# Cross-engine semaphore waits of the fused windowed cross-attention and mixture-of-experts FFN kernel: Pool start-up, SP's reload of the expanded Q and V buffers, and the expert output hand-off

A Trainium2 kernel in raw Bass, reviewed for correctness before it was run.

## The reference

~~~python
import numpy as np
import jax
import jax.numpy as jnp
def _softmax(x, axis=-1):
    return jax.nn.softmax(x, axis=axis)
def _gelu(x):
    return jax.nn.gelu(x, approximate=True)
def _silu(x):
    return jax.nn.silu(x)
def _sigmoid(x):
    return jax.nn.sigmoid(x)
def _layernorm(x, axis=-1, eps=1e-05):
    m = jnp.mean(x, axis=axis, keepdims=True)
    v = jnp.var(x, axis=axis, keepdims=True)
    return (x - m) / jnp.sqrt(v + eps)
def _scatter_add(tgt, idx, src, axis=0):
    return tgt.at[idx].add(src)
def _segment_sum(src, seg, n):
    return jax.ops.segment_sum(src, seg, n)
kernel_name = 'mk_xattn_ffn_d1_seqx_r8_5b2e82'
def setup_inputs(seed: int=0):
    np.random.seed(seed)
    _w = jnp.asarray
    def _rec_inputs():
        import jax
        import jax.numpy as jnp
        _rk = jax.random.key(seed)
        x = 7.22e-05 + 1 * jax.random.normal(jax.random.fold_in(_rk, 1), (16, 128, 128), jnp.float32)
        _lenS = 128 - jax.random.randint(jax.random.fold_in(_rk, 7), (16,), 0, max(1, 128 // 4) + 1, jnp.int32)
        _lenS2 = 128 - jax.random.randint(jax.random.fold_in(_rk, 8), (16,), 0, max(1, 128 // 4) + 1, jnp.int32)
        _ctx_1024P = jax.random.normal(jax.random.fold_in(_rk, 11), (16, 16, 128), jnp.float32)
        _ctx_1024c = jax.random.dirichlet(jax.random.fold_in(_rk, 511), 0.3 * jnp.ones((16,), jnp.float32), (16, 128))
        _ctx_1024t = jnp.einsum('bsk,bkd->bsd', _ctx_1024c, _ctx_1024P)
        _ctx_1024t = _ctx_1024t * jax.lax.rsqrt(jnp.mean(jnp.square(_ctx_1024t)) + 1e-12) * 0.953939
        ctx_1024 = 4.13588e-05 + 0.999923 * (_ctx_1024t + 0.3 * jax.random.normal(jax.random.fold_in(_rk, 611), (16, 128, 128), jnp.float32))
        return (x, ctx_1024)
    x, ctx_1024 = _rec_inputs()
    def _L0_xattn_setup():
        import jax, jax.numpy as jnp
        import numpy as np
        B, S, D, H, W = (2, 512, 128, 16, 16)
        HD = D // H
        key = jax.random.key(seed)
        ks = jax.random.split(key, 10)
        std = 0.02
        mk_w = lambda k: jax.random.normal(k, (D, D), jnp.float32) * std
        mk_b = lambda k: jax.random.normal(k, (D,), jnp.float32) * std
        return {'query': jax.random.normal(ks[0], (B, S, D), jnp.float32), 'kv': jax.random.normal(ks[1], (B, S, D), jnp.float32), 'Wq': mk_w(ks[2]), 'bq': mk_b(ks[3]), 'Wk': mk_w(ks[4]), 'bk': mk_b(ks[5]), 'Wv': mk_w(ks[6]), 'bv': mk_b(ks[7]), 'Wo': mk_w(ks[8]), 'bo': mk_b(ks[9]), 'is_causal': 1}
    _L0_xattn_all = _L0_xattn_setup()
    _L0_xattn_in = {k: v for k, v in _L0_xattn_all.items() if k in ('Wq', 'bq', 'Wk', 'bk', 'Wv', 'bv', 'Wo', 'bo')}
    del _L0_xattn_all
    def _L0_ffn_setup():
        import jax, jax.numpy as jnp
        import numpy as np
        B, S, D, H, E, K = (4, 256, 128, 512, 4, 2)
        key = jax.random.key(seed)
        ks = jax.random.split(key, 7)
        s1 = 1.0 / np.sqrt(D)
        s2 = 1.0 / np.sqrt(H)
        return {'x': jax.random.normal(ks[0], (B, S, D), jnp.float32), 'w1': jax.random.uniform(ks[1], (E, D, H), jnp.float32, -s1, s1), 'b1': jax.random.uniform(ks[2], (E, H), jnp.float32, -s1, s1), 'w2': jax.random.uniform(ks[3], (E, H, D), jnp.float32, -s2, s2), 'b2': jax.random.uniform(ks[4], (E, D), jnp.float32, -s2, s2), 'wr': jax.random.uniform(ks[5], (D, E), jnp.float32, -s1, s1), 'br': jax.random.uniform(ks[6], (E,), jnp.float32, -s1, s1)}
    _L0_ffn_all = _L0_ffn_setup()
    _L0_ffn_in = {k: v for k, v in _L0_ffn_all.items() if k in ('w1', 'b1', 'w2', 'b2', 'wr', 'br')}
    del _L0_ffn_all
    return {'x': x, 'ctx_1024': ctx_1024, 'L0_xattn_Wq': _L0_xattn_in['Wq'], 'L0_xattn_bq': _L0_xattn_in['bq'], 'L0_xattn_Wk': _L0_xattn_in['Wk'], 'L0_xattn_bk': _L0_xattn_in['bk'], 'L0_xattn_Wv': _L0_xattn_in['Wv'], 'L0_xattn_bv': _L0_xattn_in['bv'], 'L0_xattn_Wo': _L0_xattn_in['Wo'], 'L0_xattn_bo': _L0_xattn_in['bo'], 'L0_ffn_w1': _L0_ffn_in['w1'], 'L0_ffn_b1': _L0_ffn_in['b1'], 'L0_ffn_w2': _L0_ffn_in['w2'], 'L0_ffn_b2': _L0_ffn_in['b2'], 'L0_ffn_wr': _L0_ffn_in['wr'], 'L0_ffn_br': _L0_ffn_in['br']}
def reference(x, ctx_1024, L0_xattn_Wq, L0_xattn_bq, L0_xattn_Wk, L0_xattn_bk, L0_xattn_Wv, L0_xattn_bv, L0_xattn_Wo, L0_xattn_bo, L0_ffn_w1, L0_ffn_b1, L0_ffn_w2, L0_ffn_b2, L0_ffn_wr, L0_ffn_br):
    import jax
    import jax.numpy as jnp
    def _L0_xattn_ref(query, kv, Wq, bq, Wk, bk, Wv, bv, Wo, bo, is_causal):
        import jax, jax.numpy as jnp
        import numpy as np
        B, S, D, H, W = (2, 512, 128, 16, 16)
        HD = D // H
        b, s, d = query.shape
        def split_heads(x):
            return x.reshape(b, s, H, HD).transpose(0, 2, 1, 3)
        Q = split_heads(query @ Wq.T + bq)
        K = split_heads(kv @ Wk.T + bk)
        V = split_heads(kv @ Wv.T + bv)
        pad = W - 1
        Kp = jnp.pad(K, ((0, 0), (0, 0), (pad, 0), (0, 0)))
        Vp = jnp.pad(V, ((0, 0), (0, 0), (pad, 0), (0, 0)))
        idx = jnp.arange(s)[:, None] + jnp.arange(W)[None, :]
        Kw = Kp[:, :, idx]
        Vw = Vp[:, :, idx]
        scores = jnp.einsum('bhsd,bhswd->bhsw', Q, Kw) / np.sqrt(HD).astype(np.float32)
        if is_causal:
            mask = jnp.arange(W)[None, :] <= jnp.arange(s)[:, None]
            scores = jnp.where(mask[None, None], scores, -jnp.inf)
        attn = jax.nn.softmax(scores, axis=-1)
        out = jnp.einsum('bhsw,bhswd->bhsd', attn, Vw)
        out = out.transpose(0, 2, 1, 3).reshape(b, s, d)
        return out @ Wo.T + bo
    def _L0_ffn_ref(x, w1, b1, w2, b2, wr, br):
        import jax, jax.numpy as jnp
        import numpy as np
        B, S, D, H, E, K = (4, 256, 128, 512, 4, 2)
        Bx, Sx, Dx = x.shape
        xf = x.reshape(-1, Dx)
        logits = xf @ wr + br
        topk_vals, topk_idx = jax.lax.top_k(logits, K)
        gates = jax.nn.softmax(topk_vals, axis=-1)
        h = jax.nn.gelu(jnp.einsum('nd,edh->enh', xf, w1) + b1[:, None, :], approximate=False)
        y = jnp.einsum('enh,ehd->end', h, w2) + b2[:, None, :]
        c = jnp.einsum('eh,ehd->ed', jax.nn.gelu(b1, approximate=False), w2) + b2
        c_sum = c.sum(axis=0)
        yt = jnp.transpose(y, (1, 0, 2))
        y_sel = jnp.take_along_axis(yt, topk_idx[:, :, None], axis=1)
        c_sel = c[topk_idx]
        out = jnp.einsum('nk,nkd->nd', gates, y_sel - c_sel + c_sum[None, None, :])
        return out.reshape(Bx, Sx, Dx)
    x = x + _L0_xattn_ref(_layernorm(x, axis=-1), ctx_1024, L0_xattn_Wq, L0_xattn_bq, L0_xattn_Wk, L0_xattn_bk, L0_xattn_Wv, L0_xattn_bv, L0_xattn_Wo, L0_xattn_bo, 1)
    x = x + _L0_ffn_ref(_layernorm(x, axis=-1), L0_ffn_w1, L0_ffn_b1, L0_ffn_w2, L0_ffn_b2, L0_ffn_wr, L0_ffn_br)
    return x
_drawn_inputs = setup_inputs
def setup_inputs(seed=0):
    import zlib
    import numpy as np
    out = dict(_drawn_inputs(seed))
    spreads = {}
    factors = {'L0_xattn_Wq': 8.0,
     'L0_xattn_bq': 64.0,
     'L0_xattn_Wk': 8.0,
     'L0_xattn_bk': 64.0,
     'L0_xattn_bv': 8.0}
    for name, (base, spread) in spreads.items():
        noise = np.random.default_rng([zlib.crc32(name.encode()), seed]).standard_normal(out[name].shape)
        drawn = base * np.exp(spread * noise) if base else spread * noise
        out[name] = jnp.asarray(drawn.astype(out[name].dtype))
    for name, factor in factors.items():
        out[name] = (out[name] * factor).astype(out[name].dtype)
    return out
~~~

## The kernel before

This version failed with a data race:

~~~text
RaceCondition: Single-core race (core 0)
READ(neg_half) without proper synchronization with prior op WRITE(neg_half) which is Pool instruction #8, but this READ is only synchronized with Pool instructions through #4.
Prior Instruction I-115 :  PL Memset out=[dt.float32@neg_half_set:[[4, 128], [1, 4]]] mode=Const constant=3204448256 
Current Instruction I-129 :  PL TensorTensor wait:S[var_ready]>=R[Pool_tmp_126] out=[dt.float32@rstd_set:[[4, 128], [1, 4]]] in=[dt.float32@veps_set:[[4, 128], [1, 4]], dt.float32@neg_half_set:[[4, 128], [1, 4]]] op=AluOpType.pow  update:S[rstd_ready]++1
~~~

~~~python
import concourse.bass as bass
from concourse import mybir
from contextlib import ExitStack
B, S, D = 16, 128, 128
H, HD, W = 16, 8, 16
E, F = 4, 512
P = 128
EPS = 1e-5
CB = 4
CT = CB * S
CHUNKS = B // CB
QB = 16
KW = 2 * QB
NQB = S // QB
QUADS = NQB // 4
SP_ = QB + S
HG = H // 2
NC = 4
VW = 2 * HD + 1
HC = F // P
NK = E * HC
HRING = 8
FRING = 4
def xattn_ffn_kernel(nc, x, ctxT, wqkvo, w1, w2, pcols, wr, consts, out):
    fp32 = mybir.dt.float32
    f32r = mybir.dt.float32r
    bf16 = mybir.dt.bfloat16
    ALU = mybir.AluOpType
    ACT = mybir.ActivationFunctionType
    X = mybir.AxisListType.X
    with ExitStack() as stack:
        def sb(name, shape, dt=fp32):
            return stack.enter_context(nc.sbuf_tensor(name, shape, dt))
        def sem(name):
            return stack.enter_context(nc.semaphore(name))
        wa = sb("wa", [P, 4, D])
        wa_hi, wa_lo = sb("wa_hi", [P, 4, D], f32r), sb("wa_lo", [P, 4, D], f32r)
        w2_raw = sb("w2_raw", [P, NK * P])
        h_f = sb("h_f", [P, FRING, CT])
        w1_raw = h_f[:, :, :].rearrange("p r t -> p (r t)")
        w1_hi, w1_lo = sb("w1_hi", [P, NK, P], f32r), sb("w1_lo", [P, NK, P], f32r)
        w2_hi, w2_lo = sb("w2_hi", [P, NK, P], f32r), sb("w2_lo", [P, NK, P], f32r)
        cols = sb("cols", [P, 28])
        wr_raw, wr_hi, wr_lo = sb("wr_raw", [P, E]), sb("wr_hi", [P, E], f32r), sb("wr_lo", [P, E], f32r)
        cst = sb("cst", [P, 128 + 2 + 16 + 128 + 512])
        ident = cst[:, 0:128]
        first_head, second_head = cst[:, 128:129], cst[:, 129:130]
        lower = cst[:, 130:146].rearrange("p (e j) -> p e j", e=E)
        mask_l, mask_r = sb("mask_l", [KW, P], bf16), sb("mask_r", [KW, CT], bf16)
        bq, bk, bv, bo = (cols[:, i:i + 1] for i in range(4))
        b1c, b2c, brc = cols[:, 4:20], cols[:, 20:24], cols[0:E, 24:25]
        neg_half = sb("neg_half", [P, CB])
        gelu_b1 = sb("gelu_b1", [P, NK])
        csum, kappa = sb("csum", [P, 2]), sb("kappa", [P, E])
        x_all = sb("x_all", [P, B, D])
        ctx = sb("ctx", [P, CT])
        fence = sb("fence", [P, 2])
        stats, mv = sb("stats", [P, CB, 6]), sb("mv", [P, CB, 2])
        veps, rstd = sb("veps", [P, CB]), sb("rstd", [P, CB])
        xn = sb("xn", [P, CB, D])
        xt_hi, xt_lo = sb("xt_hi", [P, CT], f32r), sb("xt_lo", [P, CT], f32r)
        ct_hi, ct_lo = sb("ct_hi", [P, CT], f32r), sb("ct_lo", [P, CT], f32r)
        qT = sb("qT", [P, CT])
        q_exp = sb("q_exp", [P, H, CT])
        kT, vT = sb("kT", [P, CB, SP_]), sb("vT", [P, CB, SP_])
        v_diag = sb("v_diag", [P, CB * NQB, 2, VW])
        v_exp = sb("v_exp", [P, NC, CB * NQB, 2, VW])
        sT = sb("sT", [P, CT])
        smax = sb("smax", [P, 16])
        shifted, p_exp, pT = sb("shifted", [P, CT]), sb("p_exp", [P, CT]), sb("pT", [P, CT])
        rden = sb("rden", [P, 16])
        att = sb("att", [P, 2 * D])
        half = sb("half", [P, S])
        aT = sb("aT", [P, CT])
        at_hi, at_lo = sb("at_hi", [P, CT], f32r), sb("at_lo", [P, CT], f32r)
        oT = sb("oT", [P, CT])
        x1 = sb("x1", [P, CB, D])
        x2_hi, x2_lo = sb("x2_hi", [P, CT], f32r), sb("x2_lo", [P, CT], f32r)
        lgT = sb("lgT", [P, CT])
        lg, lgs, lge = sb("lg", [P, CB, E]), sb("lgs", [P, CB, E]), sb("lge", [P, CB, E])
        lmax = sb("lmax", [P, CB])
        gt, eq = sb("gt", [P, CB, E, E]), sb("eq", [P, CB, E, E])
        rank, gsel = sb("rank", [P, CB, E]), sb("gsel", [P, CB, E])
        gsum, gate = sb("gsum", [P, CB]), sb("gate", [P, CB, E])
        h_hi, h_lo = sb("h_hi", [P, HRING, CT], f32r), sb("h_lo", [P, HRING, CT], f32r)
        yT = sb("yT", [P, CT])
        banks = [stack.enter_context(nc.psum_tensor(f"bank{i}", [P, 512], fp32)) for i in range(8)]
        gen0, gen1, ps_s, ps_t, ps_o, h0, h1, ps_y = banks
        ps_h = [h0, h1]
        ld_attn, ld_x, ld_ctx, ld_w1, ld_w2 = (sem(n) for n in ("ld_attn", "ld_x", "ld_ctx", "ld_w1", "ld_w2"))
        zeroed, wa_split, w1_split, w2_split = (sem(n) for n in ("zeroed", "wa_split", "w1_split", "w2_split"))
        wa_hi_ready, w1_hi_ready, w2_hi_ready = (sem(n) for n in ("wa_hi_ready", "w1_hi_ready", "w2_hi_ready"))
        gelu_b1_ready, d_psum, kappa_ready = (sem(n) for n in ("gelu_b1_ready", "d_psum", "kappa_ready"))
        dve_chain, pool_chain = sem("dve_chain"), sem("pool_chain")
        var_ready, rstd_ready, xn_ready, xT_psum = (sem(n) for n in ("var_ready", "rstd_ready", "xn_ready", "xT_psum"))
        xhi_ready, xlo_ready, chi_ready, clo_ready = (sem(n) for n in ("xhi_ready", "xlo_ready", "chi_ready", "clo_ready"))
        q_psum, k_psum, v_psum = (sem(n) for n in ("q_psum", "k_psum", "v_psum"))
        qT_ready, kT_ready, vT_ready = (sem(n) for n in ("qT_ready", "kT_ready", "vT_ready"))
        qexp_loaded, vdiag_ready, vexp_loaded = (sem(n) for n in ("qexp_loaded", "vdiag_ready", "vexp_loaded"))
        s_psum, sT_ready, sc_psum, shifted_ready = (sem(n) for n in ("s_psum", "sT_ready", "sc_psum", "shifted_ready"))
        p_ready, pT_ready, o_psum, att_ready = (sem(n) for n in ("p_ready", "pT_ready", "o_psum", "att_ready"))
        at_psum, half_ready, aT_ready = (sem(n) for n in ("at_psum", "half_ready", "aT_ready"))
        ahi_ready, alo_ready, proj_psum, oT_ready, back_psum = (
            sem(n) for n in ("ahi_ready", "alo_ready", "proj_psum", "oT_ready", "back_psum"))
        lgT_psum, lgT_ready, lg_psum, lgs_ready, lge_ready, gate_ready = (
            sem(n) for n in ("lgT_psum", "lgT_ready", "lg_psum", "lgs_ready", "lge_ready", "gate_ready"))
        h_psum, h_ready, hhi_ready, hlo_ready, h_used = (
            sem(n) for n in ("h_psum", "h_ready", "hhi_ready", "hlo_ready", "h_used"))
        y_psum, yT_ready, yt_psum, y_added, out_stored = (
            sem(n) for n in ("y_psum", "yT_ready", "yt_psum", "y_added", "out_stored"))
        block = stack.enter_context(nc.Block())
        @block.sync
        def _(sp):
            sp.dma_start(cst[:, :], consts).then_inc(ld_attn, 16)
            sp.dma_start(cols[:, :], pcols).then_inc(ld_attn, 16)
            sp.dma_start(wr_raw[:, :], wr).then_inc(ld_attn, 16)
            sp.dma_start(wa[:, :, :], wqkvo).then_inc(ld_attn, 16)
            sp.dma_start(x_all[:, :, :], x.rearrange("b s d -> s b d")).then_inc(ld_x, 16)
            sp.dma_start(w1_raw[:, :], w1).then_inc(ld_w1, 16)
            sp.dma_start(w2_raw[:, :], w2).then_inc(ld_w2, 16)
            sp.wait_ge(zeroed, 1)
            with sp.Fori(0, CHUNKS) as c:
                done_batches, done_heads, experts = sp.snap(c * CB), sp.snap(c + 1), sp.snap(c * E + E)
                sp.wait_ge(clo_ready, c)
                sp.dma_start(ctx[:, :], ctxT[:, bass.ds(c * CT, CT)]).then_inc(ld_ctx, 16)
                sp.wait_ge(qT_ready, done_heads)
                sp.wait_ge(s_psum, done_batches)
                for h in range(H):
                    sp.dma_start(q_exp[HD * h:HD * (h + 1), h, :], qT[HD * h:HD * (h + 1), :]).then_inc(qexp_loaded, 16)
                sp.wait_ge(vdiag_ready, done_heads)
                sp.wait_ge(o_psum, done_batches)
                for q in range(NC):
                    sp.dma_start(v_exp[32 * q:32 * (q + 1), q, :, :, :],
                                 v_diag[32 * q:32 * (q + 1), :, :, :]).then_inc(vexp_loaded, 16)
                sp.wait_ge(y_added, experts)
                sp.dma_start(out[bass.ds(c * CB, CB), :, :].rearrange("b s d -> s b d"), x1[:, :, :]).then_inc(out_stored, 16)
            sp.wait_ge(out_stored, CHUNKS * 16)
        @block.gpsimd
        def _(pool):
            nc.gpsimd.memset(kT[:, :, 0:QB], 0.0)
            nc.gpsimd.memset(vT[:, :, 0:QB], 0.0)
            nc.gpsimd.memset(lgT[:, :], 0.0)
            nc.gpsimd.memset(neg_half[:, :], -0.5)
            nc.gpsimd.memset(v_diag[:, :, :, :], 1.0)
            nc.gpsimd.memset(q_exp[:, :, :], 0.0)
            nc.gpsimd.memset(v_exp[:, :, :, :, :], 0.0).then_inc(zeroed, 1)
            def inverse_deviation(n):
                pool.wait_ge(var_ready, n + 1)
                nc.gpsimd.tensor_tensor(rstd[:, :], veps[:, :], neg_half[:, :], ALU.pow).then_inc(rstd_ready, 1)
            with pool.Fori(0, CHUNKS) as c:
                inverse_deviation(c * 2)
                pool.wait_ge(chi_ready, c + 1)
                nc.gpsimd.tensor_tensor(ct_lo[:, :], ctx[:, :], ct_hi[:, :].bitcast(fp32), ALU.subtract).then_inc(clo_ready, 1)
                inverse_deviation(c * 2 + 1)
        @block.scalar
        def _(act):
            Id = ACT.Identity
            act.wait_ge(ld_attn, 64)
            nc.scalar.activation(wa_hi[:, :, :], wa[:, :, :], ACT.Copy)
            nc.scalar.activation(wr_hi[:, :], wr_raw[:, :], ACT.Copy)
            nc.scalar.activation(mask_l[:, :], cst[0:KW, 146:274], ACT.Copy)
            nc.scalar.activation(mask_r[:, :], cst[0:KW, 274:786], ACT.Copy)
            nc.scalar.activation(gelu_b1[:, :], b1c, ACT.Gelu).then_inc(wa_hi_ready, 1)
            act.wait_ge(ld_w1, 16)
            nc.scalar.activation(w1_hi[:, :, :].rearrange("p k m -> p (k m)"), w1_raw[:, :], ACT.Copy).then_inc(w1_hi_ready, 1)
            act.wait_ge(ld_w2, 16)
            nc.scalar.activation(w2_hi[:, :, :].rearrange("p k m -> p (k m)"), w2_raw[:, :], ACT.Copy).then_inc(w2_hi_ready, 1)
            act.wait_ge(zeroed, 1)
            def split_x(n, bank, hi, free):
                act.wait_ge(xT_psum, n + 1)
                nc.scalar.activation(hi[:, :], bank[:, :], ACT.Copy).then_inc(xhi_ready, 1)
            def project_in(c):
                act.wait_ge(ld_ctx, c * 16 + 16)
                act.wait_ge(v_psum, c)
                nc.scalar.activation(ct_hi[:, :], ctx[:, :], ACT.Copy).then_inc(chi_ready, 1)
                split_x(c * 2, gen0, xt_hi, None)
                act.wait_ge(q_psum, c + 1)
                act.wait_ge(qexp_loaded, c * 16 * H)
                nc.scalar.activation(qT[:, :], gen1[:, :], Id, bias=bq).then_inc(qT_ready, 1)
                act.wait_ge(k_psum, c + 1)
                nc.scalar.activation(kT[:, :, QB:SP_], gen0[:, :].rearrange("p (b s) -> p b s", b=CB), Id,
                                     bias=bk).then_inc(kT_ready, 1)
                act.wait_ge(v_psum, c + 1)
                nc.scalar.activation(vT[:, :, QB:SP_], gen1[:, :].rearrange("p (b s) -> p b s", b=CB), Id,
                                     bias=bv).then_inc(vT_ready, 1)
            def scores_out(n):
                act.wait_ge(s_psum, n + 1)
                act.wait_ge(sc_psum, n)
                nc.scalar.activation(sT[:, :], ps_s[:, :], ACT.Copy).then_inc(sT_ready, 1)
            def exponent(n):
                act.wait_ge(shifted_ready, n + 1)
                act.wait_ge(pT_ready, n)
                nc.scalar.activation(p_exp[:, :], shifted[:, :], ACT.Exp, scale=float(HD) ** -0.5).then_inc(p_ready, 1)
            def first_half(n):
                act.wait_ge(at_psum, n + 1)
                act.wait_ge(aT_ready, n)
                nc.scalar.activation(half[:, :].rearrange("p (g q) -> p g q", q=QB),
                                     ps_t[:, 0:2 * S].rearrange("p (g i q) -> p g i q", i=2, q=QB)[:, :, 0, :],
                                     ACT.Copy, scale=first_head).then_inc(half_ready, 1)
            def project_out(c):
                act.wait_ge(aT_ready, c * CB + CB)
                nc.scalar.activation(at_hi[:, :], aT[:, :], ACT.Copy).then_inc(ahi_ready, 1)
                act.wait_ge(proj_psum, c + 1)
                nc.scalar.activation(oT[:, :], gen0[:, :], Id, bias=bo).then_inc(oT_ready, 1)
                split_x(c * 2 + 1, gen0, x2_hi, None)
                act.wait_ge(lgT_psum, c + 1)
                nc.scalar.activation(lgT[0:E, :], gen1[0:E, :], Id, bias=brc).then_inc(lgT_ready, 1)
                act.wait_ge(lgs_ready, c + 1)
                nc.scalar.activation(lge[:, :, :], lgs[:, :, :], ACT.Exp).then_inc(lge_ready, 1)
            def hidden(c, k):
                act.wait_ge(h_psum, c * NK + k + 1)
                act.wait_ge(hlo_ready, c * NK + max(k + 1 - FRING, 0))
                nc.scalar.activation(h_f[:, k % FRING, :], ps_h[k % 2][:, :], ACT.Gelu,
                                     bias=b1c[:, k:k + 1]).then_inc(h_ready, 1)
                act.wait_ge(h_ready, c * NK + k + 1)
                act.wait_ge(h_used, c * NK + max(k + 1 - HRING, 0))
                nc.scalar.activation(h_hi[:, k % HRING, :], h_f[:, k % FRING, :], ACT.Copy).then_inc(hhi_ready, 1)
            def expert_out(c, e):
                act.wait_ge(y_psum, c * E + e + 1)
                act.wait_ge(yt_psum, c * E + e)
                nc.scalar.activation(yT[:, :], ps_y[:, :], Id, bias=kappa[:, e:e + 1]).then_inc(yT_ready, 1)
            act.wait_ge(kappa_ready, 1)
            with act.Fori(0, CHUNKS) as c:
                project_in(c)
                for b in range(CB):
                    n = c * CB + b
                    scores_out(n)
                    exponent(n)
                    first_half(n)
                project_out(c)
                for k in range(NK):
                    hidden(c, k)
                    if k % HC == HC - 1 and k >= HC:
                        expert_out(c, k // HC - 1)
                expert_out(c, E - 1)
        @block.vector
        def _(dve):
            V = nc.vector
            dve.wait_ge(wa_hi_ready, 1)
            V.tensor_tensor(wa_lo[:, :, :], wa[:, :, :], wa_hi[:, :, :].bitcast(fp32), ALU.subtract)
            V.tensor_tensor(wr_lo[:, :], wr_raw[:, :], wr_hi[:, :].bitcast(fp32), ALU.subtract).then_inc(wa_split, 1)
            dve.wait_ge(w1_hi_ready, 1)
            V.tensor_tensor(w1_lo[:, :, :].rearrange("p k m -> p (k m)"), w1_raw[:, :],
                            w1_hi[:, :, :].rearrange("p k m -> p (k m)").bitcast(fp32), ALU.subtract).then_inc(w1_split, 1)
            dve.wait_ge(w2_hi_ready, 1)
            V.tensor_tensor(w2_lo[:, :, :].rearrange("p k m -> p (k m)"), w2_raw[:, :],
                            w2_hi[:, :, :].rearrange("p k m -> p (k m)").bitcast(fp32), ALU.subtract).then_inc(w2_split, 1)
            dve.wait_ge(d_psum, 1)
            V.tensor_reduce(csum[:, 0:1], ps_y[:, 0:E], X, ALU.add)
            V.tensor_reduce(csum[:, 1:2], b2c, X, ALU.add).then_inc(dve_chain, 1)
            dve.wait_ge(dve_chain, 1)
            V.tensor_tensor(csum[:, 0:1], csum[:, 0:1], csum[:, 1:2], ALU.add).then_inc(dve_chain, 1)
            dve.wait_ge(dve_chain, 2)
            V.tensor_scalar(kappa[:, :], ps_y[:, 0:E], -1.0, csum[:, 0:1], ALU.mult, ALU.add).then_inc(kappa_ready, 1)
            dve.wait_ge(kappa_ready, 1)
            dve.wait_ge(ld_x, 16)
            SETUP = 2
            LN_LINKS, BATCH_LINKS, GATE_LINKS = 2, 2, 9
            LINKS = LN_LINKS + CB * BATCH_LINKS + 1 + LN_LINKS + GATE_LINKS
            def link(ins, value):
                ins.then_inc(dve_chain, 1)
                dve.wait_ge(dve_chain, value)
            def layer_norm(n, src, at):
                for b in range(CB):
                    last = V.bn_stats(stats[:, b, :], src[b])
                link(last, at + 1)
                V.memset(fence[:, 0:1], 0.0)
                for b in range(CB):
                    last = V.bn_aggr(mv[:, b, :], stats[:, b, :])
                link(last, at + 2)
                V.tensor_scalar(veps[:, :], mv[:, :, 1], EPS, None, ALU.add).then_inc(var_ready, 1)
                dve.wait_ge(rstd_ready, n + 1)
                dve.wait_ge(xT_psum, n)
                for b in range(CB):
                    last = V.tensor_scalar(xn[:, b, :], src[b], mv[:, b, 0:1], rstd[:, b:b + 1],
                                           ALU.subtract, ALU.mult)
                last.then_inc(xn_ready, 1)
            def values_in(c):
                dve.wait_ge(vT_ready, c + 1)
                dve.wait_ge(vexp_loaded, c * 16 * NC)
                for b in range(CB):
                    last = V.transpose(v_diag[:, b * NQB:(b + 1) * NQB, :, 0:2 * HD], windows(vT, b))
                last.then_inc(vdiag_ready, 1)
            def windows(t, b):
                a = t[:, b, 0:KW]
                return bass.AP(a.tensor, a.offset, [list(a.ap[0]), [QB, NQB], [1, KW]])
            def split_lo(n, bank, hi, lo):
                dve.wait_ge(xhi_ready, n + 1)
                V.tensor_tensor(lo[:, :], bank[:, :], hi[:, :].bitcast(fp32), ALU.subtract).then_inc(xlo_ready, 1)
            def softmax(n, at):
                dve.wait_ge(sc_psum, n + 1)
                blocks = ps_t[:, :].rearrange("p (g k) -> p g k", k=KW)
                link(V.tensor_reduce(smax[:, :], blocks, X, ALU.max), at + 1)
                dve.wait_ge(p_ready, n)
                V.tensor_tensor(shifted[:, :].rearrange("p (g k) -> p g k", k=KW), blocks,
                                smax[:, :, None].to_broadcast([P, 16, KW]), ALU.subtract).then_inc(shifted_ready, 1)
            def probabilities(n):
                dve.wait_ge(p_ready, n + 1)
                dve.wait_ge(o_psum, n)
                V.transpose(pT[:, :], p_exp[:, :]).then_inc(pT_ready, 1)
            def normalize(n, at):
                dve.wait_ge(o_psum, n + 1)
                o = ps_o[:, 0:16 * VW].rearrange("p (g v) -> p g v", v=VW)
                link(V.reciprocal(rden[:, :], o[:, :, 2 * HD]), at + 1)
                dve.wait_ge(at_psum, n)
                V.tensor_tensor(att[:, :].rearrange("p (g v) -> p g v", v=2 * HD), o[:, :, 0:2 * HD],
                                rden[:, :, None].to_broadcast([P, 16, 2 * HD]), ALU.mult).then_inc(att_ready, 1)
            def second_half(n, b):
                dve.wait_ge(half_ready, n + 1)
                V.scalar_tensor_tensor(aT[:, b * S:(b + 1) * S].rearrange("p (g q) -> p g q", q=QB),
                                       ps_t[:, 0:2 * S].rearrange("p (g i q) -> p g i q", i=2, q=QB)[:, :, 1, :],
                                       second_head, half[:, :].rearrange("p (g q) -> p g q", q=QB),
                                       ALU.mult, ALU.add).then_inc(aT_ready, 1)
            def gates(c, at):
                dve.wait_ge(lg_psum, c + 1)
                link(V.tensor_copy(lg[:, :, :], gen0[:, :].rearrange("p (b e) -> p b e", b=CB)[:, :, 0:E]), at + 1)
                link(V.tensor_reduce(lmax[:, :], lg[:, :, :], X, ALU.max), at + 2)
                V.tensor_tensor(lgs[:, :, :], lg[:, :, :], lmax[:, :, None].to_broadcast([P, CB, E]),
                                ALU.subtract).then_inc(lgs_ready, 1)
                others = lg[:, :, None, :].to_broadcast([P, CB, E, E])
                own = lg[:, :, :, None].to_broadcast([P, CB, E, E])
                V.tensor_tensor(gt[:, :, :, :], others, own, ALU.is_gt)
                link(V.tensor_tensor(eq[:, :, :, :], others, own, ALU.is_equal), at + 3)
                link(V.tensor_tensor(eq[:, :, :, :], eq[:, :, :, :], lower[:, None, :, :].to_broadcast([P, CB, E, E]),
                                     ALU.mult), at + 4)
                link(V.tensor_tensor(gt[:, :, :, :], gt[:, :, :, :], eq[:, :, :, :], ALU.add), at + 5)
                link(V.tensor_reduce(rank[:, :, :], gt[:, :, :, :], X, ALU.add), at + 6)
                dve.wait_ge(lge_ready, c + 1)
                link(V.scalar_tensor_tensor(gsel[:, :, :], rank[:, :, :], 2.0, lge[:, :, :], ALU.is_lt, ALU.mult), at + 7)
                link(V.tensor_reduce(gsum[:, :], gsel[:, :, :], X, ALU.add), at + 8)
                link(V.reciprocal(gsum[:, :], gsum[:, :]), at + 9)
                V.tensor_tensor(gate[:, :, :], gsel[:, :, :], gsum[:, :, None].to_broadcast([P, CB, E]),
                                ALU.mult).then_inc(gate_ready, 1)
            def hidden_lo(c, k):
                dve.wait_ge(hhi_ready, c * NK + k + 1)
                V.tensor_tensor(h_lo[:, k % HRING, :], h_f[:, k % FRING, :], h_hi[:, k % HRING, :].bitcast(fp32),
                                ALU.subtract).then_inc(hlo_ready, 1)
            def add_expert(c, e):
                dve.wait_ge(yt_psum, c * E + e + 1)
                dve.wait_ge(gate_ready, c + 1)
                dve.wait_ge(y_added, c * E + e)
                for b in range(CB):
                    last = V.scalar_tensor_tensor(x1[:, b, :], ps_y[:, b * S:(b + 1) * S], gate[:, b, e:e + 1],
                                                  x1[:, b, :], ALU.mult, ALU.add)
                last.then_inc(y_added, 1)
            with dve.Fori(0, CHUNKS) as c:
                at = c * LINKS + SETUP
                layer_norm(c * 2, [x_all[:, bass.ds(c * CB + b, 1), :].rearrange("p o d -> p (o d)") for b in range(CB)], at)
                split_lo(c * 2, gen0, xt_hi, xt_lo)
                values_in(c)
                at = at + 2
                for b in range(CB):
                    n = c * CB + b
                    softmax(n, at + 2 * b)
                    probabilities(n)
                    normalize(n, at + 2 * b + 1)
                    second_half(n, b)
                at = at + 2 * CB
                dve.wait_ge(ahi_ready, c + 1)
                V.tensor_tensor(at_lo[:, :], aT[:, :], at_hi[:, :].bitcast(fp32), ALU.subtract).then_inc(alo_ready, 1)
                dve.wait_ge(back_psum, c + 1)
                dve.wait_ge(out_stored, c * 16)
                link(V.tensor_tensor(x1[:, :, :], gen1[:, :].rearrange("p (b d) -> p b d", b=CB),
                                     x_all[:, bass.ds(c * CB, CB), :], ALU.add), at + 1)
                layer_norm(c * 2 + 1, [x1[:, b, :] for b in range(CB)], at + 1)
                split_lo(c * 2 + 1, gen0, x2_hi, x2_lo)
                gates(c, at + 3)
                for k in range(NK):
                    hidden_lo(c, k)
                    if k % HC == HC - 1 and k >= HC:
                        add_expert(c, k // HC - 1)
                add_expert(c, E - 1)
        @block.tensor
        def _(pe):
            mm = nc.tensor.matmul
            def split_mm(ps, w_hi, w_lo, r_hi, r_lo, start=True, stop=True):
                mm(ps, w_hi, r_hi, start=start, stop=False)
                mm(ps, w_hi, r_lo, start=False, stop=False)
                return mm(ps, w_lo, r_hi, start=False, stop=stop)
            def transposes(bank, src, width=P):
                for b in range(CB):
                    last = nc.tensor.transpose(bank[:, b * P:(b + 1) * P], src(b), ident)
                return last
            def setup():
                pe.wait_ge(wa_hi_ready, 1)
                pe.wait_ge(ld_w2, 16)
                for e in range(E):
                    for k in range(HC):
                        i = e * HC + k
                        last = mm(ps_y[:, e:e + 1], w2_raw[:, i * P:(i + 1) * P], gelu_b1[:, i:i + 1],
                                  start=(k == 0), stop=(k == HC - 1))
                last.then_inc(d_psum, 1)
            def project_in(c):
                pe.wait_ge(xn_ready, c * 2 + 1)
                pe.wait_ge(gate_ready, c)
                transposes(gen0, lambda b: xn[:, b, :]).then_inc(xT_psum, 1)
                pe.wait_ge(xlo_ready, c * 2 + 1)
                pe.wait_ge(lgT_ready, c)
                split_mm(gen1[:, :], wa_hi[:, 0, :], wa_lo[:, 0, :], xt_hi[:, :], xt_lo[:, :]).then_inc(q_psum, 1)
                pe.wait_ge(clo_ready, c + 1)
                split_mm(gen0[:, :], wa_hi[:, 1, :], wa_lo[:, 1, :], ct_hi[:, :], ct_lo[:, :]).then_inc(k_psum, 1)
                pe.wait_ge(qT_ready, c + 1)
                split_mm(gen1[:, :], wa_hi[:, 2, :], wa_lo[:, 2, :], ct_hi[:, :], ct_lo[:, :]).then_inc(v_psum, 1)
            def scores(c, b, n):
                if b == 0:
                    pe.wait_ge(kT_ready, c + 1)
                    pe.wait_ge(qexp_loaded, (c + 1) * 16 * H)
                pe.wait_ge(sT_ready, n)
                mm(ps_s[:, :], mask_l[:, :], mask_r[:, :], start=True, stop=False, skip_group_check=True)
                for quad in range(QUADS):
                    for j in range(4):
                        t = QB * (4 * quad + j)
                        last = mm(ps_s[32 * j:32 * (j + 1), quad * 256:(quad + 1) * 256], kT[:, b, t:t + KW],
                                  q_exp[:, :, b * S + t:b * S + t + QB], start=False, stop=True,
                                  skip_group_check=True)
                last.then_inc(s_psum, 1)
            def score_rows(n):
                pe.wait_ge(sT_ready, n + 1)
                pe.wait_ge(aT_ready, n)
                transposes(ps_t, lambda i: sT[:, i * P:(i + 1) * P]).then_inc(sc_psum, 1)
            def attend(c, b, n):
                if b == 0:
                    pe.wait_ge(vexp_loaded, (c + 1) * 16 * NC)
                pe.wait_ge(pT_ready, n + 1)
                pe.wait_ge(att_ready, n)
                for quad in range(QUADS):
                    for g in range(2):
                        for j in range(4):
                            i = quad * 2 + g
                            last = mm(ps_o[32 * j:32 * (j + 1), i * NC * VW:(i + 1) * NC * VW],
                                      pT[:, (4 * i + j) * KW:(4 * i + j + 1) * KW],
                                      v_exp[:, :, b * NQB + 4 * quad + j, g, :], start=True, stop=True,
                                      skip_group_check=True)
                last.then_inc(o_psum, 1)
            def attention_columns(n):
                pe.wait_ge(att_ready, n + 1)
                for quad in range(QUADS):
                    last = nc.tensor.transpose(ps_t[:, quad * P:(quad + 1) * P], att[:, quad * P:(quad + 1) * P], ident)
                last.then_inc(at_psum, 1)
            def project_out(c):
                pe.wait_ge(alo_ready, c + 1)
                pe.wait_ge(kT_ready, c + 1)
                split_mm(gen0[:, :], wa_hi[:, 3, :], wa_lo[:, 3, :], at_hi[:, :], at_lo[:, :]).then_inc(proj_psum, 1)
                pe.wait_ge(oT_ready, c + 1)
                pe.wait_ge(vT_ready, c + 1)
                transposes(gen1, lambda b: oT[:, b * P:(b + 1) * P]).then_inc(back_psum, 1)
                pe.wait_ge(xn_ready, c * 2 + 2)
                transposes(gen0, lambda b: xn[:, b, :]).then_inc(xT_psum, 1)
                pe.wait_ge(xlo_ready, c * 2 + 2)
                split_mm(gen1[0:E, :], wr_hi[:, :], wr_lo[:, :], x2_hi[:, :], x2_lo[:, :]).then_inc(lgT_psum, 1)
                pe.wait_ge(lgT_ready, c + 1)
                transposes(gen0, lambda b: lgT[:, b * P:(b + 1) * P]).then_inc(lg_psum, 1)
            def first_layer(c, k):
                pe.wait_ge(h_ready, c * NK + max(k - 1, 0))
                split_mm(ps_h[k % 2][:, :], w1_hi[:, k, :], w1_lo[:, k, :], x2_hi[:, :], x2_lo[:, :]).then_inc(h_psum, 1)
            def second_layer(c, k):
                e = k // HC
                pe.wait_ge(hlo_ready, c * NK + k + 1)
                if k % HC == 0:
                    pe.wait_ge(y_added, c * E + e)
                r = k % HRING
                last = split_mm(ps_y[:, :], w2_hi[:, k, :], w2_lo[:, k, :], h_hi[:, r, :], h_lo[:, r, :],
                                start=(k % HC == 0), stop=(k % HC == HC - 1))
                last.then_inc(h_used, 1)
            def expert_rows(c, e):
                pe.wait_ge(yT_ready, c * E + e + 1)
                transposes(ps_y, lambda b: yT[:, b * P:(b + 1) * P]).then_inc(yt_psum, 1)
            setup()
            pe.wait_ge(wa_split, 1)
            pe.wait_ge(w1_split, 1)
            pe.wait_ge(w2_split, 1)
            pe.wait_ge(kappa_ready, 1)
            with pe.Fori(0, CHUNKS) as c:
                project_in(c)
                for b in range(CB):
                    n = c * CB + b
                    scores(c, b, n)
                    score_rows(n)
                    attend(c, b, n)
                    attention_columns(n)
                project_out(c)
                for k in range(HC):
                    first_layer(c, k)
                for k in range(NK):
                    if k + HC < NK:
                        first_layer(c, k + HC)
                    second_layer(c, k)
                    if k % HC == HC - 1:
                        expert_rows(c, k // HC)
_SHAPES = {"x": (B, S, D), "ctxT": (D, B * S), "wqkvo": (D, 4, D), "w1": (D, NK * P), "w2": (P, NK * D),
           "pcols": (P, 28), "wr": (D, E), "consts": (P, 786)}
def constants():
    import numpy as np
    c = np.zeros((P, 786), np.float32)
    c[:, 0:128] = np.eye(P)
    head = (np.arange(P) // HD) % 2
    c[:, 128] = head == 0
    c[:, 129] = head == 1
    c[:, 130:146] = (np.arange(E)[None, :] < np.arange(E)[:, None]).reshape(1, 16)
    for quad in range(QUADS):
        for q in range(QB):
            for j in range(4):
                for k in range(KW):
                    last = min(q + W, 2 * q + 1) if quad == 0 and j == 0 else q + W
                    if not q + 1 <= k <= last:
                        c[quad * QB + q, 146 + j * KW + k] = -1e30
            c[quad * QB + q, 274 + quad * 256 + q + QB * np.arange(H)] = 1.0
    return c
def kernel(**inputs):
    import numpy as np
    import concourse.bacc as bacc
    from concourse import mybir as mb
    from concourse.bass_utils import run_bass_kernel_spmd
    a = {k: np.ascontiguousarray(v) for k, v in inputs.items()}
    order = np.arange(D).reshape(2, NC, 2, HD).transpose(1, 0, 2, 3).reshape(-1)
    wv, bv = a["L0_xattn_Wv"][order, :], a["L0_xattn_bv"][order]
    br = np.zeros(P, np.float32)
    br[:E] = a["L0_ffn_br"]
    arrays = {
        "x": a["x"],
        "ctxT": a["ctx_1024"].transpose(2, 0, 1).reshape(D, B * S),
        "wqkvo": np.stack([a["L0_xattn_Wq"].T, a["L0_xattn_Wk"].T, wv.T, a["L0_xattn_Wo"].T], axis=1),
        "w1": a["L0_ffn_w1"].reshape(E, D, HC, P).transpose(1, 0, 2, 3).reshape(D, NK * P),
        "w2": a["L0_ffn_w2"].reshape(E, HC, P, D).transpose(2, 0, 1, 3).reshape(P, NK * D),
        "pcols": np.concatenate([
            np.stack([a["L0_xattn_bq"], a["L0_xattn_bk"], bv, a["L0_xattn_bo"]], axis=1),
            a["L0_ffn_b1"].reshape(NK, P).T, a["L0_ffn_b2"].T, br[:, None], np.zeros((P, 3), np.float32)], axis=1),
        "wr": a["L0_ffn_wr"],
        "consts": constants(),
    }
    arrays = {k: np.ascontiguousarray(v) for k, v in arrays.items()}
    nc = bacc.Bacc("TRN2", target_bir_lowering=False, num_devices=1)
    aps = [nc.dram_tensor(f"in_{k}", arrays[k].shape, mb.dt.from_np(arrays[k].dtype), kind="ExternalInput").ap()
           for k in _SHAPES]
    out = nc.dram_tensor("out", (B, S, D), mb.dt.float32, kind="ExternalOutput").ap()
    xattn_ffn_kernel(nc, *aps, out)
    r = run_bass_kernel_spmd(nc, [{f"in_{k}": v for k, v in arrays.items()}], core_ids=[0])
    return r.results[0]["out"]
~~~

## The change

The revision orders Pool's set-up memsets before its power operation by making Pool wait on its own `zeroed` semaphore. It drops `y_psum` and lets ScalarE learn that an expert's second layer is finished from the running `h_used` count. The guards against overwriting `q_exp` and `v_exp` move from the SP queue to the engines that produce the data SP waits for. The SP offsets are snapped once per trip.

~~~diff
--- before.py
+++ after.py
@@ -105,10 +105,10 @@
         lgT_psum, lgT_ready, lg_psum, lgs_ready, lge_ready, gate_ready = (
             sem(n) for n in ("lgT_psum", "lgT_ready", "lg_psum", "lgs_ready", "lge_ready", "gate_ready"))
         h_psum, h_ready, hhi_ready, hlo_ready, h_used = (
             sem(n) for n in ("h_psum", "h_ready", "hhi_ready", "hlo_ready", "h_used"))
-        y_psum, yT_ready, yt_psum, y_added, out_stored = (
-            sem(n) for n in ("y_psum", "yT_ready", "yt_psum", "y_added", "out_stored"))
+        yT_ready, yt_psum, y_added, out_stored = (
+            sem(n) for n in ("yT_ready", "yt_psum", "y_added", "out_stored"))
         block = stack.enter_context(nc.Block())
         @block.sync
         def _(sp):
             sp.dma_start(cst[:, :], consts).then_inc(ld_attn, 16)
@@ -120,21 +120,20 @@
             sp.dma_start(w2_raw[:, :], w2).then_inc(ld_w2, 16)
             sp.wait_ge(zeroed, 1)
             with sp.Fori(0, CHUNKS) as c:
                 done_batches, done_heads, experts = sp.snap(c * CB), sp.snap(c + 1), sp.snap(c * E + E)
+                first_token = sp.snap(c * CT)
                 sp.wait_ge(clo_ready, c)
-                sp.dma_start(ctx[:, :], ctxT[:, bass.ds(c * CT, CT)]).then_inc(ld_ctx, 16)
+                sp.dma_start(ctx[:, :], ctxT[:, bass.ds(first_token, CT)]).then_inc(ld_ctx, 16)
                 sp.wait_ge(qT_ready, done_heads)
-                sp.wait_ge(s_psum, done_batches)
                 for h in range(H):
                     sp.dma_start(q_exp[HD * h:HD * (h + 1), h, :], qT[HD * h:HD * (h + 1), :]).then_inc(qexp_loaded, 16)
                 sp.wait_ge(vdiag_ready, done_heads)
-                sp.wait_ge(o_psum, done_batches)
                 for q in range(NC):
                     sp.dma_start(v_exp[32 * q:32 * (q + 1), q, :, :, :],
                                  v_diag[32 * q:32 * (q + 1), :, :, :]).then_inc(vexp_loaded, 16)
                 sp.wait_ge(y_added, experts)
-                sp.dma_start(out[bass.ds(c * CB, CB), :, :].rearrange("b s d -> s b d"), x1[:, :, :]).then_inc(out_stored, 16)
+                sp.dma_start(out[bass.ds(done_batches, CB), :, :].rearrange("b s d -> s b d"), x1[:, :, :]).then_inc(out_stored, 16)
             sp.wait_ge(out_stored, CHUNKS * 16)
         @block.gpsimd
         def _(pool):
             nc.gpsimd.memset(kT[:, :, 0:QB], 0.0)
@@ -146,8 +145,9 @@
             nc.gpsimd.memset(v_exp[:, :, :, :, :], 0.0).then_inc(zeroed, 1)
             def inverse_deviation(n):
                 pool.wait_ge(var_ready, n + 1)
                 nc.gpsimd.tensor_tensor(rstd[:, :], veps[:, :], neg_half[:, :], ALU.pow).then_inc(rstd_ready, 1)
+            pool.wait_ge(zeroed, 1)
             with pool.Fori(0, CHUNKS) as c:
                 inverse_deviation(c * 2)
                 pool.wait_ge(chi_ready, c + 1)
                 nc.gpsimd.tensor_tensor(ct_lo[:, :], ctx[:, :], ct_hi[:, :].bitcast(fp32), ALU.subtract).then_inc(clo_ready, 1)
@@ -175,8 +175,9 @@
                 nc.scalar.activation(ct_hi[:, :], ctx[:, :], ACT.Copy).then_inc(chi_ready, 1)
                 split_x(c * 2, gen0, xt_hi, None)
                 act.wait_ge(q_psum, c + 1)
                 act.wait_ge(qexp_loaded, c * 16 * H)
+                act.wait_ge(s_psum, c * CB)
                 nc.scalar.activation(qT[:, :], gen1[:, :], Id, bias=bq).then_inc(qT_ready, 1)
                 act.wait_ge(k_psum, c + 1)
                 nc.scalar.activation(kT[:, :, QB:SP_], gen0[:, :].rearrange("p (b s) -> p b s", b=CB), Id,
                                      bias=bk).then_inc(kT_ready, 1)
@@ -215,9 +216,9 @@
                 act.wait_ge(h_ready, c * NK + k + 1)
                 act.wait_ge(h_used, c * NK + max(k + 1 - HRING, 0))
                 nc.scalar.activation(h_hi[:, k % HRING, :], h_f[:, k % FRING, :], ACT.Copy).then_inc(hhi_ready, 1)
             def expert_out(c, e):
-                act.wait_ge(y_psum, c * E + e + 1)
+                act.wait_ge(h_used, c * NK + (e + 1) * HC)
                 act.wait_ge(yt_psum, c * E + e)
                 nc.scalar.activation(yT[:, :], ps_y[:, :], Id, bias=kappa[:, e:e + 1]).then_inc(yT_ready, 1)
             act.wait_ge(kappa_ready, 1)
             with act.Fori(0, CHUNKS) as c:
@@ -277,8 +278,9 @@
                 last.then_inc(xn_ready, 1)
             def values_in(c):
                 dve.wait_ge(vT_ready, c + 1)
                 dve.wait_ge(vexp_loaded, c * 16 * NC)
+                dve.wait_ge(o_psum, c * CB)
                 for b in range(CB):
                     last = V.transpose(v_diag[:, b * NQB:(b + 1) * NQB, :, 0:2 * HD], windows(vT, b))
                 last.then_inc(vdiag_ready, 1)
             def windows(t, b):
~~~

## The check

The check is the build for the chip, then a run in the instruction-level simulator with its race detector on. The run must end, and the outputs must be finite and agree with the reference within bounds. The ways it can end:

A. it passes
B. a data race: two accesses to the same memory (SBUF, PSUM or DRAM) that nothing orders, a PSUM bank conflict among them
C. a semaphore race: a wait that different increments can meet, or an increment or clear that is not ordered with a wait and can change what the wait sees
D. deadlock or hang: instructions wait on each other for ever, whether the build finds the cycle, the simulator stops, or the run times out
E. NaN or inf turns up in an output or on the way
F. wrong values: finite, but they differ from the reference by more than the check allows
G. a read of memory that was never written or still holds another tile's data, or an access out of bounds
H. the build refuses the kernel: no space, an operand or instruction that the hardware rules do not allow, or a check of the builder such as low-precision accumulation
I. the chip stops the program with an error

## The review, before the run

**Pool set-up.** `zeroed` is incremented by the last memset (`v_exp`). `pool.wait_ge(zeroed, 1)` before the loop therefore orders `neg_half` ahead of every `pow`. Each later `rstd` write follows `var_ready`, which VectorE increments after its earlier `rstd` reads. `veps` is rewritten only after `rstd_ready`.

**Expert hand-off.** `y_psum` had waiters and no increment. `h_used` rises once per `second_layer`, 16 per trip.
- `expert_out(c, e)` waits for `c * NK + (e + 1) * HC`, that is 4, 8, 12, 16 in trip 0. These are the last matmuls of each expert.
- PE then stops in `expert_rows` on `yT_ready`, so `ps_y` is not rewritten under ScalarE.
- The next expert's first `second_layer` waits on `y_added`, so VectorE's reads are finished too.

**Deadlock in the FFN.** ScalarE runs hidden 0..7, `expert_out(0)`, hidden 8..11, `expert_out(1)`, and so on.
- At PE k=3, `first_layer(7)` precedes `expert_rows(0)`, so hidden(7) can finish.
- Hidden(8) needs `h_used` 1, already met. Hidden(15) needs 8, met before PE k=11 blocks.
- VectorE runs hidden_lo 0..7 before `add_expert(0)`, which supplies `hlo_ready` in time. No cycle was found.

**Moved waits.** SP overwrites `q_exp` after `qT_ready` c+1. ScalarE's `qT` write now follows `act.wait_ge(s_psum, c * CB)`, so all earlier score matmuls are done. SP overwrites `v_exp` after `vdiag_ready` c+1, and VectorE waited on `o_psum` c*CB first. Both orders are transitive and complete.

**DMA counts.** `qexp_loaded` gains 16×16=256 per trip and `vexp_loaded` gains 64. Every wait is for a whole-trip total. The next batch cannot be issued before the previous total is observed, through `qT_ready` and `vdiag_ready`. `ld_ctx` and `out_stored` have one DMA per trip, gated by `clo_ready` and `y_added`.

**dve_chain.** The set-up adds 2. A trip has 2 + 8 + 1 + 2 + 9 = 22 links, equal to `LINKS`. All VectorE read-after-write pairs in the layer norm, softmax, normalise and gates are linked. `x1` accumulation is ordered by `y_added`.

**PSUM banks.** ScalarE and VectorE both read gen0, `ps_t` and `ps_y`, but in sequence through `xhi_ready`, `half_ready`, and `yT_ready` followed by `yt_psum`. PE rewrites follow waits such as `xlo_ready`, `qT_ready`, `kT_ready`, `oT_ready`, `gate_ready`, `aT_ready` or `y_added`. In `scores`, the mask matmul sets the written bits of the whole bank. The `start=False` quadrant matmuls then accumulate, as the Trainium skill's PSUM page describes. In `attend`, each start is a complete single-matmul group on its own columns.

**Rings.** `h_f` (4 slots) waits for `hlo_ready` k-3. `h_hi` and `h_lo` (8 slots) wait for `h_used` k-7. `h_f` also aliases `w1_raw`, whose readers finish before `kappa_ready`.

**Layout and numerics.**
- The key window is k = q+1..q+16, with the 2q+1 cap in the first block. This matches the reference mask, including its zero padding.
- The V row order gives (nc, g, pair, hd), which `attend` and the two parity masks undo. The ones column gives denominators of at least 1.
- -1e30 stays finite and its exponential is 0.
- `kappa` = c_sum minus gelu(b1)·w2 is algebraically right.
- The three-term f32r splits keep the top-2 choice close to fp32.

**Uninitialised reads.** The padding of `kT` and `vT`, the unused `lgT` rows, the off-diagonal `q_exp` and `v_exp`, and the ones column are all memset behind `zeroed`.

**Least trust.** Everything after the first layer norm lies past the earlier failure point. The weakest place is `values_in`, where `V.transpose` reads overlapping windows and writes a split 2×16 destination. Flat 32×32 block order gives the right layout. The snapped SP offsets used inside `bass.ds` are a smaller build risk.

Chances: A 0.74, B 0.07, C 0.02, D 0.03, E 0.02, F 0.05, G 0.02, H 0.04, I 0.01.

Forecast: A

## The result

The version passed the check.

## Why

**Pool's constant.** This edit answers the one failure that a shown run reported. The earlier run stopped because the `pow` read `neg_half` while it was synchronized with Pool only through instruction #4, and the memset was #8. Program order on Pool did not count as an order.

`zeroed` is raised by the `v_exp` memset, which comes after the `neg_half` memset. `pool.wait_ge(zeroed, 1)` stands ahead of the loop, so every trip's `pow` follows that write. Had the increment been attached to a memset ahead of `neg_half`, the same report should return (not run).

**Expert hand-off.** In the earlier version `y_psum` had a wait in `expert_out` and no increment anywhere. PE would have stopped in `expert_rows` on `yT_ready` while ScalarE stopped on `y_psum`. The race came first, so that hang was not run.

The new wait is `act.wait_ge(h_used, c * NK + (e + 1) * HC)`. Each `second_layer` adds one to `h_used`, so trip 0 waits for 4, 8, 12 and 16, each reached by the last matmul of that expert's group.

- A target one too low would let ScalarE read `ps_y` while the last accumulation is still open.
- A target one too high would hang at whichever expert it stood, because PE reaches any later `second_layer` only after `expert_rows`, which needs this very `yT_ready`.

The order around it also closes. In code order ScalarE runs hidden 0 to 7 and then `expert_out(0)`. PE issues `first_layer(7)` and `second_layer(3)` before `expert_rows(0)`, so hidden 7 gets its `h_psum`. VectorE runs `hidden_lo` 0 to 7 before `add_expert(0)`. `second_layer(4)` then waits on `y_added`, so VectorE has finished with `ps_y` before PE writes it again.

**Reload of `q_exp`.** SP overwrites it after `qT_ready` reaches c+1. ScalarE raises that only after `act.wait_ge(s_psum, c * CB)`, when all score matmuls of the previous trips are done. ScalarE had already waited for the same number in the previous trip's last `scores_out`, through `act.wait_ge(s_psum, n + 1)`. The new line restates an order that the code had.

**Reload of `v_exp`.** SP waits for `vdiag_ready`, which follows `dve.wait_ge(o_psum, c * CB)` on VectorE. The previous trip's last `normalize` had also waited for that value. `vdiag_ready` also follows `vT_ready` and `v_psum`, and PE raises `v_psum` with a matmul that comes after the previous trip's last `attend`, so this order too stood without the new line.

**DMA totals.** `qexp_loaded` gains 256 and `vexp_loaded` gains 64 in each trip. Every wait asks for a whole-trip total. The next set cannot start until ScalarE or VectorE has seen the old total, so increments of two sets do not mix.

**Not settled.** One pass does not show which of the other edits were needed. The old SP waits asked for the same values, so the move of those waits is not shown to have fixed anything. The same holds for the use of `first_token` and `done_batches` as offsets.

## On a chip

The pass is a simulator result, and no run on a chip is shown. The Trainium skill's page "ScalarE: Activation LUTs" says that the functions are table approximations, with `exp` measured up to 165 ULP off; with no run on a chip shown, the margin of the `Exp` and `Gelu` steps, and of a top-2 choice that follows from near-equal logits, remains open on silicon.

## The review in hindsight

The forecast was right, and the deciding step was the hand-off trace: "These are the last matmuls of each expert." The review tied `h_used` to the values 4, 8, 12 and 16. It then walked the three queues past PE's stop in `expert_rows`, which is where a wrong target would have hung or raced. It also saw that `y_psum` had waiters and no increment, a second fault hidden behind the reported one.

One point could have been sharper. On the moved waits it wrote that ScalarE's `qT` write "now follows" the `s_psum` wait. `scores_out` and `normalize` had already made ScalarE and VectorE wait for the same values at the end of the previous trip. Seeing that would have closed the suspicion without relying on the new lines.

The doubts it kept, the overlapping windows in `V.transpose` and the snapped offsets in `bass.ds`, did not turn into a failure in this run.

## What to carry to other kernels

When a race report names two instructions of one engine, check that the reader waits, directly or through another engine that has waited, on a semaphore that the writer, or a later compute instruction of the same engine, raises when it completes, or that an explicit drain stands between the two; an increment on a `nop`, or on a later DMA, with no such wait or drain ahead of it, does not show that the write has landed. The earlier run shows that program order alone was not accepted. After such a fix, list every semaphore's waits against its increments, since the first failure can hide a wait that nothing ever meets. When a running count replaces a dedicated semaphore, write out the target for each trip, and check that the count can reach it before the producer blocks on the consumer.
